# Mamba, Fourier and top-2 mixture-of-experts image block

A Trainium2 kernel in raw Bass, and a series of changes to it. Each change is traced through the code, then its result is given.

The kernel processes 128 images in 8 blocks of 16, and each engine runs its own `Fori(0, NBLK)` loop. `sp` loads `xin` and stores `outT`; `dve` builds `tokT` in four steps; `pe` transposes and multiplies into the eight PSUM banks of `ps`; `act` copies results out and applies table functions; `pool` does elementwise work on SBUF tensors. In the middle of a block, 48 states run through a two-slot pipeline. For each state `pe` spreads B and C into `psB` and `psC`, `act` makes `a` and `m`, `dve` makes `dBu`, `q` and the scan `xs`, `pool` multiplies `q` and `xs` into `z`, and `pe` accumulates `z` into `psY`. All order between engines comes from counting semaphores, some of which `pool` raises with start-up memsets, one for each of the two slots.

## The inputs

The reference program's inputs, by name, type and shape:

~~~text
x: float32 [128, 64, 64, 4]
cls_tok: float32 [1, 1, 64]
L0_tok_W: float32 [128, 4]
L0_tok_b: float32 [128]
L0_attn_ln1_g: float32 [64]
L0_attn_ln1_b: float32 [64]
L0_attn_mln_g: float32 [64]
L0_attn_mln_b: float32 [64]
L0_attn_w_in: float32 [64, 256]
L0_attn_conv_w: float32 [4, 128]
L0_attn_conv_b: float32 [128]
L0_attn_w_xproj: float32 [128, 100]
L0_attn_w_dt: float32 [4, 128]
L0_attn_b_dt: float32 [128]
L0_attn_A_log: float32 [128, 48]
L0_attn_D: float32 [128]
L0_attn_w_out: float32 [128, 64]
L0_attn_ln2_g: float32 [64]
L0_attn_ln2_b: float32 [64]
L0_attn_fc1_w: float32 [64, 128]
L0_attn_bn1_s: float32 [128]
L0_attn_bn1_b: float32 [128]
L0_attn_Wr: float32 [128, 128]
L0_attn_Wi: float32 [128, 128]
L0_attn_rb: float32 [128]
L0_attn_ib: float32 [128]
L0_attn_fc2_w: float32 [128, 64]
L0_attn_bn2_s: float32 [64]
L0_attn_bn2_b: float32 [64]
L0_ffn_router_w: float32 [8, 64]
L0_ffn_w1: float32 [8, 64, 64]
L0_ffn_b1: float32 [8, 64]
L0_ffn_w2: float32 [8, 64, 64]
L0_ffn_b2: float32 [8, 64]
~~~

## The kernel

This version passes the check below.

~~~python
from contextlib import ExitStack
import concourse.bass as bass
from concourse import mybir
F32 = mybir.dt.float32
BF16 = mybir.dt.bfloat16
ALU = mybir.AluOpType
ACT = mybir.ActivationFunctionType
AX_X = mybir.AxisListType.X
NIMG, GRID, CH = 128, 64, 64
NF = 4
L = GRID + 1
DIN = 2 * CH
DTR, DST, DCONV = CH // 16, 48, 4
NE = 8
NFREQ = L // 2 + 1
BI = 16
HI = BI // 2
NBLK = NIMG // BI
T = BI * L
TH = HI * L
Q = T // 4
IQ = BI // 4
NG, GR = 3, 16
BANK = 512
HALF_LN = 13.815510557964274
PACK = dict(
    tok=(NF + 1, 128), ident=(128, 128), center=(128, 128), avg=(128, 128), w_in=(256, 128), conv_w=(DCONV, 128),
    conv_b=(1, 128), b_dt=(1, 128), D=(1, 128), rb=(1, 128), ib=(1, 128), ln1_g=(1, 128), ln1_b=(1, 128),
    mln_g=(1, 128), mln_b=(1, 128), ln2_g=(1, 128), ln2_b=(1, 128), bn2_s=(1, 128), bn2_b=(1, 128), cls=(1, 128),
    b1=(4, 128), A_log=(DST, 128), w_dtr=(DTR, 128), w_bc=(NG * 96, 128), w_dt=(128, DTR), onehot=(32, 96),
    w_out=(CH, 128), fc1=(128, 128), bn1_s=(128, 128), bn1_b=(BANK, 1), Wr=(128, 128), Wi=(128, 128),
    fc2=(CH, 128), dft=(2 * NFREQ, L), idft=(L, 2 * NFREQ), router=(NE, 128), w1=(4 * 128, 128), w2=(4 * CH, 128),
    b2=(CH, NE), pick=(4 * 128, NE), rank=(NE, 128))
PACK_AT = {}
_at = 0
for _name, (_w, _) in PACK.items():
    PACK_AT[_name] = _at
    _at += _w
PACK_COLS = _at
def build(nc, x, packed, out):
    with ExitStack() as ctx:
        def sb(name, shape, dt=F32):
            return ctx.enter_context(nc.sbuf_tensor(name, shape, dt))
        def sem(name):
            return ctx.enter_context(nc.semaphore(name))
        pack = sb("pack", [128, PACK_COLS])
        def w(name):
            cols, rows = PACK[name]
            return pack[0:rows, PACK_AT[name]:PACK_AT[name] + cols]
        eps_col = sb("eps_col", [128, 4])
        mean_h = sb("mean_h", [128, 128])
        tokw = sb("tokw", [128, NF + 1])
        Aneg = sb("Aneg", [128, DST])
        Ahalf = sb("Ahalf", [128, DST])
        Aexp = sb("Aexp", [128, DST])
        half_ident = sb("half_ident", [128, 128])
        diagD = sb("diagD", [128, 128])
        diag_conv = sb("diag_conv", [128, DCONV, 128])
        conv_bh = sb("conv_bh", [128, 1])
        w_out_half = sb("w_out_half", [128, CH])
        fc1s = sb("fc1s", [128, 128])
        negWi = sb("negWi", [128, 128])
        sel = sb("sel", [96, 32, 128], BF16)
        ones_row = sb("ones_row", [1, L])
        not_last = sb("not_last", [128, BI, L])
        xin = sb("xin", [128, 4, 2, CH * NF])
        tokT = sb("tokT", [128, 2 * 4, CH])
        H = sb("H", [128, TH])
        ln_sq = sb("ln_sq", [128, TH])
        ln_r = sb("ln_r", [128, TH])
        ln_y = sb("ln_y", [128, TH])
        x0 = sb("x0", [128, TH])
        h1 = sb("h1", [128, TH])
        h2 = sb("h2", [128, TH])
        xm_pad = sb("xm_pad", [128, BI, L + DCONV - 1])
        th = sb("th", [128, T])
        gate2 = sb("gate2", [128, T])
        vh = sb("vh", [128, T])
        u = sb("u", [128, T])
        dts = sb("dts", [DTR, T])
        s_relu = sb("s_relu", [128, T])
        s_abs = sb("s_abs", [128, T])
        s_exp = sb("s_exp", [128, T])
        s_log = sb("s_log", [128, T])
        delta = sb("delta", [128, T + 1])
        dsum = sb("dsum", [128, T])
        du = sb("du", [128, T])
        pf = sb("pf", [64, NG, T])
        rest = sb("rest", [64, T])
        stack = sb("stack", [96, NG, T], BF16)
        a = sb("a", [128, 2, BI, L])
        m = sb("m", [128, 2, T])
        dBu = sb("dBu", [128, 2, T])
        q = sb("q", [128, 2, T])
        xs = sb("xs", [128, 2, T])
        z = sb("z", [128, 2, T])
        yg = s_relu
        x1 = h1
        h3 = h2
        def whole(t3d):
            return t3d[:, :, :].rearrange("p a b -> p (a b)")
        fT = whole(q)[0:L, 0:4 * BANK]
        ri = whole(xs)[:, 0:BI * 2 * NFREQ].rearrange("p (b c) -> p b c", b=4)
        xx = whole(m)[:, 0:BI * 2 * NFREQ].rearrange("p (e f) -> p e f", e=BI)
        gmat = whole(m)[0:2 * NFREQ, BI * 2 * NFREQ:BI * 2 * NFREQ + 2 * BANK]
        hx = sb("hx", [128, TH])
        ff = sb("ff", [128, TH])
        hA = sb("hA", [128, TH])
        xf = sb("xf", [128, TH])
        lg = sb("lg", [L, BI, NE])
        lg2 = sb("lg2", [L, BI, NE])
        eq = sb("eq", [L, BI, NE])
        key = sb("key", [L, BI, NE])
        oh1 = sb("oh1", [L, BI, NE])
        oh2 = sb("oh2", [L, BI, NE])
        stat = sb("stat", [L, 8, BI])
        comb = sb("comb", [L, BI, NE])
        combT = th[0:NE, :]
        hid = z[:, 0, :].rearrange("p (k c) -> p k c", k=2)
        gated = z[:, 1, :].rearrange("p (k c) -> p k c", k=2)
        fin = vh[:, 0:TH]
        outT = sb("outT", [L, HI, 2, CH])
        ps = ctx.enter_context(nc.psum_tensor("ps", [128, 8, BANK], F32))
        flat = ps[:, :, :].rearrange("p b c -> p (b c)")
        Y0, B0, C0 = 0, 3 * BANK, 3 * BANK + T
        psY, psB, psC = (flat[:, o:o + T] for o in (Y0, B0, C0))
        def pieces(start):
            o = start
            while o < start + T:
                e = min(start + T, (o // BANK + 1) * BANK)
                yield o, o - start, e - o
                o = e
        def quarters(t2d):
            return t2d.rearrange("p (k c) -> p k c", c=Q)
        names = """packed_in x_in prep_wait prepped memset_done tok_mean tokw_ready A_exp tok_step h_turned h_ready
            ln_centered ln_squared ln_var ln_log ln_rstd ln_scaled ln_done xm_ready res_ready xm_padded res_tanh
            gate_ready conv_ready conv_tanh conv_half u_ready dt_ready dts_ready v_ready soft_relu soft_abs soft_exp
            soft_log soft_step du_ready dsum_ready bc_ready bc_copied split_step
            a_ready m_ready BC_ready dBu_ready x_done q_done z_done y_added
            yg_ready proj_ready x1_ready f_ready fT_ready dft_ready ri_ready mix_ready xx_ready fc2_ready gmat_ready
            ff_ready ff_scaled hx_ready hA_ready hx2_ready logits_ready route_step pair_exp comb_turned combT_ready
            hid_ready hid_done bcast_ready gated_ready acc_done fin_ready out_turned outT_ready out_stored"""
        s = {n: sem(n) for n in names.split()}
        NPREP = 12
        NBUF = 2
        LNS = 5
        RS = 19
        MS = 8
        x_v = x.rearrange("(n h k e) i j f -> n (e i) k h (j f)", n=NBLK, h=2, k=4)
        out_v = out.rearrange("(n h e) l c -> n h l e c", n=NBLK, h=2)
        block = ctx.enter_context(nc.Block())
        @block.sync
        def _(sp):
            sp.dma_start(pack[:, :], packed).then_inc(s["packed_in"], 16)
            with sp.Fori(0, NBLK) as i:
                sp.wait_ge(s["tok_step"], i * 4)
                for h in range(2):
                    sp.dma_start(xin[:, :, h, :], x_v[i, :, :, h, :]).then_inc(s["x_in"], 16)
                sp.wait_ge(s["outT_ready"], i + 1)
                for h in range(2):
                    sp.dma_start(out_v[i, h], outT[:, :, h, :]).then_inc(s["out_stored"], 16)
            sp.wait_ge(s["out_stored"], 32 * NBLK)
        @block.gpsimd
        def _(pool):
            for k, v in enumerate((1e-5, 1e-3, 1.0, HALF_LN)):
                pool.memset(eps_col[:, k:k + 1], v).then_inc(s["memset_done"], 1)
            pool.memset(mean_h[:, :], 1.0 / 128).then_inc(s["memset_done"], 1)
            pool.memset(ones_row[:, :], 1.0).then_inc(s["memset_done"], 1)
            pool.memset(delta[:, T:T + 1], 0.0).then_inc(s["memset_done"], 1)
            pool.memset(xm_pad[:, :, 0:DCONV - 1], 0.0).then_inc(s["memset_done"], 1)
            pool.memset(not_last[:, :, 0:L - 1], 1.0).then_inc(s["memset_done"], 1)
            pool.memset(not_last[:, :, L - 1:L], 0.0).then_inc(s["memset_done"], 1)
            for p in range(NBUF):
                pool.memset(a[:, p, :, 0:1], 0.0).then_inc(s["x_done"], 1)
                pool.memset(m[:, p, 0:1], 0.0).then_inc(s["q_done"], 1)
                pool.memset(xs[:, p, 0:1], 0.0).then_inc(s["z_done"], 1)
                pool.memset(z[:, p, 0:1], 0.0).then_inc(s["y_added"], 1)
            with pool.Fori(0, NBLK) as i:
                pool.wait_ge(s["soft_step"], i * 4 + 1)
                pool.tensor_tensor(s_abs[:, :], s_exp[:, :], s_abs[:, :], ALU.subtract).then_inc(s["soft_step"], 1)
                pool.wait_ge(s["soft_step"], i * 4 + 2)
                pool.wait_ge(s["soft_log"], i + 1)
                pool.tensor_tensor(s_log[:, :], s_abs[:, :], s_log[:, :], ALU.add).then_inc(s["soft_step"], 1)
                pool.wait_ge(s["soft_step"], i * 4 + 3)
                pool.tensor_tensor(delta[:, 0:T], s_log[:, :], s_relu[:, :], ALU.add).then_inc(s["soft_step"], 1)
                pool.wait_ge(s["soft_step"], i * 4 + 4)
                pool.tensor_tensor(du[:, :], delta[:, 0:T], u[:, :], ALU.mult).then_inc(s["du_ready"], 1)
                for g in range(NG):
                    pool.wait_ge(s["bc_copied"], (i * NG + g + 1) * 2)
                    pool.tensor_tensor(rest[:, :], pf[:, g, :], stack[0:64, g, :], ALU.subtract)\
                        .then_inc(s["split_step"], 1)
                    pool.wait_ge(s["split_step"], (i * NG + g) * 3 + 1)
                    pool.tensor_tensor(stack[0:64, g, :], pf[:, g, :], stack[0:64, g, :], ALU.subtract)\
                        .then_inc(s["split_step"], 1)
                    pool.wait_ge(s["split_step"], (i * NG + g) * 3 + 2)
                    pool.tensor_tensor(stack[0:32, g, :], rest[0:32, :], stack[0:32, g, :], ALU.subtract)\
                        .then_inc(s["split_step"], 1)
                    if g < NG - 1:
                        pool.wait_ge(s["split_step"], (i * NG + g) * 3 + 3)
                with pool.Fori(0, DST // 2) as j:
                    for p in range(2):
                        n = i * DST + j * 2 + p
                        pool.wait_ge(s["x_done"], n + 1 + NBUF)
                        pool.wait_ge(s["q_done"], n + 1 + NBUF)
                        pool.wait_ge(s["y_added"], n + 1)
                        pool.tensor_tensor(z[:, p, :], q[:, p, :], xs[:, p, :], ALU.mult)\
                            .then_inc(s["z_done"], 1)
                pool.wait_ge(s["x1_ready"], i + 1)
                pool.tensor_tensor(hx[:, :], H[:, :], x1[:, :], ALU.add).then_inc(s["hx_ready"], 1)
                pool.wait_ge(s["hA_ready"], i + 1)
                pool.wait_ge(s["ln_done"], i * LNS + 5)
                pool.tensor_tensor(hx[:, :], hA[:, :], xf[:, :], ALU.add).then_inc(s["hx2_ready"], 1)
        @block.scalar
        def _(act):
            act.wait_ge(s["packed_in"], 16)
            act.activation(Aexp[:, :], w("A_log"), ACT.Exp).then_inc(s["A_exp"], 1)
            act.wait_ge(s["tok_mean"], 1)
            act.activation(tokw[:, :], ps[:, 0, 0:NF + 1], ACT.Copy).then_inc(s["tokw_ready"], 1)
            act.wait_ge(s["memset_done"], 10)
            act.wait_ge(s["prepped"], NPREP)
            def layer_norm(i, k, eps):
                n = i * LNS + k + 1
                act.wait_ge(s["ln_centered"], n)
                act.activation(ln_sq[:, :].rearrange("p (b c) -> p b c", c=Q), ps[:, 0:2, 0:Q], ACT.Square)\
                    .then_inc(s["ln_squared"], 1)
                act.wait_ge(s["ln_var"], n)
                act.activation(ln_r[:, :].rearrange("p (b c) -> p b c", c=Q), ps[:, 2:4, 0:Q], ACT.Ln,
                               bias=eps_col[:, eps:eps + 1]).then_inc(s["ln_log"], 1)
                act.wait_ge(s["ln_log"], n)
                act.activation(ln_r[:, :], ln_r[:, :], ACT.Exp, scale=-0.5).then_inc(s["ln_rstd"], 1)
            with act.Fori(0, NBLK) as i:
                act.wait_ge(s["h_turned"], i + 1)
                Hv = H[:, :].rearrange("p (e l) -> p e l", l=L)
                act.activation(Hv[:, :, 1:L], ps[:, 0, :].rearrange("p (e l) -> p e l", l=GRID), ACT.Copy)\
                    .then_inc(s["h_ready"], 1)
                for k in range(3):
                    layer_norm(i, k, 0 if k == 0 else 1)
                act.wait_ge(s["xm_ready"], i + 1)
                act.activation(xm_pad[:, :, DCONV - 1:].rearrange("p (k e) l -> p k e l", e=IQ),
                               ps[:, 0:4, 0:Q].rearrange("p k (e l) -> p k e l", l=L), ACT.Copy)\
                    .then_inc(s["xm_padded"], 1)
                act.wait_ge(s["res_ready"], i + 1)
                act.activation(quarters(th[:, :]), ps[:, 4:8, 0:Q], ACT.Tanh, scale=0.5).then_inc(s["res_tanh"], 1)
                act.wait_ge(s["conv_ready"], i + 1)
                act.activation(quarters(vh[:, :]), ps[:, 0:4, 0:Q], ACT.Identity, bias=conv_bh[:, :], scale=0.5)\
                    .then_inc(s["conv_half"], 1)
                act.wait_ge(s["gate_ready"], i + 1)
                act.activation(quarters(th[:, :]), ps[:, 0:4, 0:Q], ACT.Tanh, bias=conv_bh[:, :], scale=0.5)\
                    .then_inc(s["conv_tanh"], 1)
                act.wait_ge(s["dt_ready"], i + 1)
                act.activation(quarters(dts[:, :]), ps[0:DTR, 4:8, 0:Q], ACT.Copy).then_inc(s["dts_ready"], 1)
                act.wait_ge(s["v_ready"], i + 1)
                act.activation(quarters(s_abs[:, :]), ps[:, 0:4, 0:Q], ACT.Abs, bias=w("b_dt")).then_inc(s["soft_abs"], 1)
                act.activation(quarters(s_relu[:, :]), ps[:, 0:4, 0:Q], ACT.Relu, bias=w("b_dt"))\
                    .then_inc(s["soft_relu"], 1)
                act.wait_ge(s["soft_abs"], i + 1)
                act.activation(s_exp[:, :], s_abs[:, :], ACT.Exp, scale=-1.0).then_inc(s["soft_exp"], 1)
                act.wait_ge(s["soft_exp"], i + 1)
                act.activation(s_log[:, :], s_exp[:, :], ACT.Ln, bias=eps_col[:, 2:3]).then_inc(s["soft_log"], 1)
                for g in range(NG):
                    b = 4 if g % 2 == 0 else 0
                    act.wait_ge(s["bc_ready"], i * NG + g + 1)
                    act.activation(quarters(stack[:, g, :]), ps[0:96, b:b + 4, 0:Q], ACT.Copy)\
                        .then_inc(s["bc_copied"], 1)
                    act.activation(quarters(pf[:, g, :]), ps[0:64, b:b + 4, 0:Q], ACT.Copy)\
                        .then_inc(s["bc_copied"], 1)
                act.wait_ge(s["soft_step"], i * 4 + 4)
                act.wait_ge(s["dsum_ready"], i + 1)
                dv = delta[:, 0:T].rearrange("p (e l) -> p e l", l=L)
                with act.Fori(0, DST // 2) as j:
                    for p in range(2):
                        n = i * DST + j * 2 + p
                        col = bass.ds(j * 2 + p, 1)
                        act.wait_ge(s["x_done"], n + 1)
                        act.activation(a[:, p, :, 1:L], dv[:, :, 1:L], ACT.Exp, scale=Aneg[:, col])\
                            .then_inc(s["a_ready"], 1)
                        act.wait_ge(s["q_done"], n + 1)
                        act.activation(m[:, p, :], dsum[:, :], ACT.Tanh, scale=Ahalf[:, col],
                                       bias=eps_col[:, 3:4]).then_inc(s["m_ready"], 1)
                layer_norm(i, 3, 1)
                act.wait_ge(s["f_ready"], i + 1)
                act.activation(fT[:, :].rearrange("p (b c) -> p b c", c=BANK), ps[0:L, 0:4, :], ACT.Relu)\
                    .then_inc(s["fT_ready"], 1)
                act.wait_ge(s["dft_ready"], i + 1)
                act.activation(ri[:, :, :], ps[:, 4:8, 0:4 * 2 * NFREQ], ACT.Copy).then_inc(s["ri_ready"], 1)
                act.wait_ge(s["mix_ready"], i + 1)
                for c, bias in ((0, "rb"), (1, "ib")):
                    act.activation(xx[:, :, c * NFREQ:(c + 1) * NFREQ].rearrange("p (b e) f -> p b e f", b=2),
                                   ps[:, 2 * c:2 * c + 2, 0:8 * NFREQ].rearrange("p b (e f) -> p b e f", f=NFREQ),
                                   ACT.Relu, bias=w(bias)).then_inc(s["xx_ready"], 1)
                act.wait_ge(s["fc2_ready"], i + 1)
                act.activation(gmat[:, :].rearrange("p (b c) -> p b c", c=BANK), ps[0:2 * NFREQ, 4:6, :], ACT.Copy)\
                    .then_inc(s["gmat_ready"], 1)
                layer_norm(i, 4, 0)
                act.wait_ge(s["route_step"], i * RS + 13)
                act.activation(stat[:, 5, :], stat[:, 4, :], ACT.Exp).then_inc(s["pair_exp"], 1)
                act.wait_ge(s["comb_turned"], i + 1)
                act.activation(quarters(combT[:, :]), ps[0:NE, 4:8, 0:Q], ACT.Copy).then_inc(s["combT_ready"], 1)
                for st in range(MS):
                    k, p = st // 2, st % 2
                    act.wait_ge(s["hid_ready"], i * MS + st + 1)
                    if st >= 2:
                        act.wait_ge(s["gated_ready"], i * MS + st - 1)
                    act.activation(hid[:, p, :].rearrange("p (b c) -> p b c", c=Q), ps[:, 2 * p:2 * p + 2, 0:Q],
                                   ACT.Gelu, bias=w("b1")[:, k:k + 1]).then_inc(s["hid_done"], 1)
                act.wait_ge(s["out_turned"], i + 1)
                act.wait_ge(s["out_stored"], 32 * i)
                act.activation(outT[:, :, :, :].rearrange("p (b e) h c -> p b (e h c)", b=2), ps[0:L, 0:2, :], ACT.Copy)\
                    .then_inc(s["outT_ready"], 1)
        @block.vector
        def _(dve):
            dve.wait_ge(s["packed_in"], 16)
            dve.wait_ge(s["A_exp"], 1)
            dve.tensor_scalar(Aneg[:, :], Aexp[:, :], -1.0, None, ALU.mult).then_inc(s["prepped"], 1)
            dve.tensor_scalar(Ahalf[:, :], Aexp[:, :], -0.5, None, ALU.mult).then_inc(s["prepped"], 1)
            dve.tensor_scalar(half_ident[:, :], w("ident"), 0.5, None, ALU.mult).then_inc(s["prepped"], 1)
            dve.tensor_scalar(diagD[:, :], w("ident"), w("D"), None, ALU.mult).then_inc(s["prepped"], 1)
            for k in range(DCONV):
                dve.tensor_scalar(diag_conv[:, k, :], w("ident"), w("conv_w")[:, k:k + 1], None, ALU.mult)\
                    .then_inc(s["prepped"], 1)
            dve.tensor_scalar(conv_bh[:, :], w("conv_b"), 0.5, None, ALU.mult).then_inc(s["prepped"], 1)
            dve.tensor_scalar(w_out_half[:, :], w("w_out"), 0.5, None, ALU.mult).then_inc(s["prepped"], 1)
            dve.tensor_tensor(fc1s[:, :], w("fc1"), w("bn1_s"), ALU.mult).then_inc(s["prepped"], 1)
            dve.tensor_scalar(negWi[:, :], w("Wi"), -1.0, None, ALU.mult).then_inc(s["prepped"], 1)
            Hv = H[:, :].rearrange("p (e l) -> p e l", l=L)
            dve.tensor_copy(Hv[:, :, 0:1], w("cls").unsqueeze(2).to_broadcast([128, HI, 1])).then_inc(s["prep_wait"], 1)
            dve.tensor_copy(sel[:, :, :], w("onehot").unsqueeze(2).to_broadcast([96, 32, 128]))\
                .then_inc(s["prep_wait"], 1)
            dve.wait_ge(s["tokw_ready"], 1)
            dve.wait_ge(s["memset_done"], 10)
            def two(t2d):
                return t2d.rearrange("p (b c) -> p b c", c=Q)
            def layer_norm(i, k, dst, g=None, b=None, affine=0):
                dve.wait_ge(s["ln_rstd"], i * LNS + k + 1)
                c = ps[:, 0:2, 0:Q]
                if g is None:
                    dve.tensor_tensor(two(dst[:, :]), c, two(ln_r[:, :]), ALU.mult).then_inc(s["ln_done"], 1)
                    return
                dve.scalar_tensor_tensor(two(ln_y[:, :]), c, w(g), two(ln_r[:, :]), ALU.mult, ALU.mult)\
                    .then_inc(s["ln_scaled"], 1)
                dve.wait_ge(s["ln_scaled"], i * 3 + affine + 1)
                dve.tensor_scalar(dst[:, :], ln_y[:, :], w(b), None, ALU.add).then_inc(s["ln_done"], 1)
            with dve.Fori(0, NBLK) as i:
                dve.wait_ge(s["x_in"], i * 32 + 32)
                xv = xin[:, :, :, :].rearrange("p k h (j f) -> p (k h) j f", f=NF)
                dve.tensor_scalar(tokT[:, :, :], xv[:, :, :, 0], tokw[:, 0:1], tokw[:, NF:NF + 1], ALU.mult, ALU.add)\
                    .then_inc(s["tok_step"], 1)
                for f in range(1, NF):
                    dve.wait_ge(s["tok_step"], i * 4 + f)
                    dve.scalar_tensor_tensor(tokT[:, :, :], xv[:, :, :, f], tokw[:, f:f + 1], tokT[:, :, :],
                                             ALU.mult, ALU.add).then_inc(s["tok_step"], 1)
                layer_norm(i, 0, x0)
                layer_norm(i, 1, h1, "ln1_g", "ln1_b", 0)
                layer_norm(i, 2, h2, "mln_g", "mln_b", 1)
                dve.wait_ge(s["res_tanh"], i + 1)
                dve.scalar_tensor_tensor(quarters(gate2[:, :]), quarters(th[:, :]), 1.0, ps[:, 4:8, 0:Q],
                                         ALU.add, ALU.mult).then_inc(s["gate_ready"], 1)
                dve.wait_ge(s["conv_tanh"], i + 1)
                dve.wait_ge(s["conv_half"], i + 1)
                dve.scalar_tensor_tensor(u[:, :], th[:, :], 1.0, vh[:, :], ALU.add, ALU.mult).then_inc(s["u_ready"], 1)
                dve.wait_ge(s["soft_exp"], i + 1)
                dve.tensor_scalar(s_abs[:, :], s_exp[:, :], 1.0, -1.0, ALU.add, ALU.add).then_inc(s["soft_step"], 1)
                dve.wait_ge(s["soft_step"], i * 4 + 4)
                keep = not_last[:, :, :].rearrange("p e l -> p (e l)")
                dve.tensor_tensor_scan(dsum[:, ::-1], delta[:, T:0:-1], keep[:, ::-1], 0.0, ALU.add, ALU.mult)\
                    .then_inc(s["dsum_ready"], 1)
                with dve.Fori(0, DST // 2) as j:
                    for p in range(2):
                        n = i * DST + j * 2 + p
                        dve.wait_ge(s["du_ready"], i + 1)
                        dve.wait_ge(s["BC_ready"], n + 1)
                        dve.wait_ge(s["x_done"], n + 1)
                        dve.tensor_tensor(dBu[:, p, :], psB, du[:, :], ALU.mult).then_inc(s["dBu_ready"], 1)
                        dve.wait_ge(s["m_ready"], n + 1)
                        dve.wait_ge(s["z_done"], n + 1)
                        dve.scalar_tensor_tensor(q[:, p, :], m[:, p, :], 1.0, psC, ALU.add, ALU.mult)\
                            .then_inc(s["q_done"], 1)
                        dve.wait_ge(s["a_ready"], n + 1)
                        dve.wait_ge(s["dBu_ready"], n + 1)
                        dve.tensor_tensor_scan(xs[:, p, :], a[:, p, :, :].rearrange("p e l -> p (e l)"), dBu[:, p, :], 0.0,
                                               ALU.mult, ALU.add).then_inc(s["x_done"], 1)
                dve.wait_ge(s["y_added"], (i + 1) * DST + NBUF)
                dve.tensor_tensor(yg[:, :], psY, gate2[:, :], ALU.mult).then_inc(s["yg_ready"], 1)
                dve.wait_ge(s["proj_ready"], i + 1)
                dve.tensor_tensor(two(x1[:, :]), ps[:, 3:5, 0:Q], two(x0[:, :]), ALU.add).then_inc(s["x1_ready"], 1)
                layer_norm(i, 3, h3, "ln2_g", "ln2_b", 2)
                dve.wait_ge(s["ff_ready"], i + 1)
                dve.tensor_scalar(two(ff[:, :]), ps[:, 0:2, 0:Q], w("bn2_s"), w("bn2_b"), ALU.mult, ALU.add)\
                    .then_inc(s["ff_scaled"], 1)
                dve.wait_ge(s["ff_scaled"], i + 1)
                dve.wait_ge(s["hx_ready"], i + 1)
                dve.tensor_tensor(hA[:, :], ff[:, :], hx[:, :], ALU.add).then_inc(s["hA_ready"], 1)
                layer_norm(i, 4, xf)
                def wide(k):
                    return stat[:, k, :].unsqueeze(2).to_broadcast([L, BI, NE])
                step = [0]
                def then(ins):
                    step[0] += 1
                    ins.then_inc(s["route_step"], 1)
                    dve.wait_ge(s["route_step"], i * RS + step[0])
                rank = w("rank")[0:L, :].unsqueeze(1).to_broadcast([L, BI, NE])
                dve.wait_ge(s["logits_ready"], i + 1)
                then(dve.tensor_copy(lg[:, :, :].rearrange("p (h e) x -> p h (e x)", h=2), ps[0:L, 4:6, 0:HI * NE]))
                then(dve.tensor_reduce(stat[:, 0, :], lg[:, :, :], AX_X, ALU.max))
                then(dve.tensor_tensor(eq[:, :, :], lg[:, :, :], wide(0), ALU.is_equal))
                then(dve.tensor_tensor(key[:, :, :], eq[:, :, :], rank, ALU.mult))
                then(dve.tensor_reduce(stat[:, 1, :], key[:, :, :], AX_X, ALU.max))
                then(dve.tensor_tensor(oh1[:, :, :], key[:, :, :], wide(1), ALU.is_equal))
                then(dve.scalar_tensor_tensor(lg2[:, :, :], oh1[:, :, :], -1e30, lg[:, :, :], ALU.mult, ALU.add))
                then(dve.tensor_reduce(stat[:, 2, :], lg2[:, :, :], AX_X, ALU.max))
                then(dve.tensor_tensor(eq[:, :, :], lg2[:, :, :], wide(2), ALU.is_equal))
                then(dve.tensor_tensor(key[:, :, :], eq[:, :, :], rank, ALU.mult))
                then(dve.tensor_reduce(stat[:, 3, :], key[:, :, :], AX_X, ALU.max))
                then(dve.tensor_tensor(oh2[:, :, :], key[:, :, :], wide(3), ALU.is_equal))
                then(dve.tensor_tensor(stat[:, 4, :], stat[:, 2, :], stat[:, 0, :], ALU.subtract))
                dve.wait_ge(s["pair_exp"], i + 1)
                then(dve.tensor_scalar(stat[:, 6, :], stat[:, 5, :], 1.0, None, ALU.add))
                then(dve.reciprocal(stat[:, 6, :], stat[:, 6, :]))
                then(dve.tensor_tensor(stat[:, 7, :], stat[:, 5, :], stat[:, 6, :], ALU.mult))
                then(dve.tensor_tensor(oh1[:, :, :], oh1[:, :, :], wide(6), ALU.mult))
                then(dve.tensor_tensor(oh2[:, :, :], oh2[:, :, :], wide(7), ALU.mult))
                then(dve.tensor_tensor(comb[:, :, :], oh1[:, :, :], oh2[:, :, :], ALU.add))
                for st in range(MS):
                    p = st % 2
                    n = i * MS + st
                    dve.wait_ge(s["hid_done"], n + 1)
                    dve.wait_ge(s["bcast_ready"], n + 1)
                    if st >= 2:
                        dve.wait_ge(s["acc_done"], n - 1)
                    dve.tensor_tensor(two(gated[:, p, :]), ps[:, 6:8, 0:Q], two(hid[:, p, :]), ALU.mult)\
                        .then_inc(s["gated_ready"], 1)
                dve.wait_ge(s["acc_done"], i * MS + MS)
                dve.wait_ge(s["hx2_ready"], i + 1)
                dve.tensor_tensor(two(fin[:, :]), ps[:, 4:6, 0:Q], two(hx[:, :]), ALU.add).then_inc(s["fin_ready"], 1)
        @block.tensor
        def _(pe):
            def mm(o, lhsT, rhs, start=True, stop=True):
                return pe.matmul(o, lhsT, rhs, start=start, stop=stop, skip_group_check=True)
            pe.wait_ge(s["packed_in"], 16)
            pe.wait_ge(s["memset_done"], 10)
            mm(ps[:, 0, 0:NF + 1], mean_h[:, :], w("tok")).then_inc(s["tok_mean"], 1)
            pe.wait_ge(s["prepped"], NPREP)
            pe.wait_ge(s["prep_wait"], 2)
            pe.wait_ge(s["tokw_ready"], 1)
            def layer_norm(src):
                def part(i, k):
                    for b in range(2):
                        last = mm(ps[:, b, 0:Q], w("center"), src[:, b * Q:(b + 1) * Q])
                    last.then_inc(s["ln_centered"], 1)
                    pe.wait_ge(s["ln_squared"], i * LNS + k + 1)
                    for b in range(2):
                        last = mm(ps[:, 2 + b, 0:Q], w("avg"), ln_sq[:, b * Q:(b + 1) * Q])
                    last.then_inc(s["ln_var"], 1)
                return part
            def lo(h):
                return slice(CH * h, CH * h + CH)
            with pe.Fori(0, NBLK) as i:
                pe.wait_ge(s["tok_step"], i * 4 + 4)
                pe.wait_ge(s["outT_ready"], i)
                tv = tokT[:, :, :].rearrange("p (k h) j -> p k (h j)", h=2)
                for k in range(4):
                    last = pe.transpose(ps[:, 0, k * 128:(k + 1) * 128], tv[:, k, :], w("ident"))
                last.then_inc(s["h_turned"], 1)
                pe.wait_ge(s["h_ready"], i + 1)
                layer_norm(H)(i, 0)
                pe.wait_ge(s["ln_done"], i * LNS + 1)
                layer_norm(x0)(i, 1)
                pe.wait_ge(s["ln_done"], i * LNS + 2)
                layer_norm(h1)(i, 2)
                pe.wait_ge(s["ln_done"], i * LNS + 3)
                for c, name in ((0, "xm_ready"), (1, "res_ready")):
                    for k in range(4):
                        h = k // 2
                        last = mm(ps[:, 4 * c + k, 0:Q], w("w_in")[lo(h), c * 128:(c + 1) * 128],
                                  h2[lo(h), (k % 2) * Q:(k % 2 + 1) * Q])
                    last.then_inc(s[name], 1)
                pe.wait_ge(s["xm_padded"], i + 1)
                for k in range(4):
                    for tap in range(DCONV):
                        last = mm(ps[:, k, 0:Q], diag_conv[:, tap, :], xm_pad[:, k * IQ:(k + 1) * IQ, tap:tap + L],
                                  start=(tap == 0), stop=(tap == DCONV - 1))
                last.then_inc(s["conv_ready"], 1)
                pe.wait_ge(s["u_ready"], i + 1)
                for k in range(4):
                    last = mm(ps[0:DTR, 4 + k, 0:Q], w("w_dtr"), u[:, k * Q:(k + 1) * Q])
                last.then_inc(s["dt_ready"], 1)
                pe.wait_ge(s["dts_ready"], i + 1)
                for k in range(4):
                    last = mm(ps[:, k, 0:Q], w("w_dt"), dts[:, k * Q:(k + 1) * Q])
                last.then_inc(s["v_ready"], 1)
                for g in range(NG):
                    b = 4 if g % 2 == 0 else 0
                    if g == 1:
                        pe.wait_ge(s["soft_abs"], i + 1)
                        pe.wait_ge(s["soft_relu"], i + 1)
                    if g == 2:
                        pe.wait_ge(s["bc_copied"], i * NG * 2 + 2)
                    for k in range(4):
                        last = mm(ps[0:96, b + k, 0:Q], w("w_bc")[:, g * 96:(g + 1) * 96], u[:, k * Q:(k + 1) * Q])
                    last.then_inc(s["bc_ready"], 1)
                pe.wait_ge(s["bc_copied"], i * NG * 2 + 6)
                pe.wait_ge(s["split_step"], (i + 1) * NG * 3)
                for o, t, c in pieces(Y0):
                    mm(flat[:, o:o + c], diagD[:, :], u[:, t:t + c], stop=False)
                def spread(n, g, r):
                    pe.wait_ge(s["q_done"], n + NBUF)
                    for o, t, c in pieces(B0):
                        last = mm(flat[:, o:o + c], sel[:, bass.ds(r, 1), :].rearrange("p a b -> p (a b)"),
                                  stack[:, g, t:t + c])
                    for o, t, c in pieces(C0):
                        last = mm(flat[:, o:o + c], sel[:, bass.ds(GR + r, 1), :].rearrange("p a b -> p (a b)"),
                                  stack[:, g, t:t + c])
                    last.then_inc(s["BC_ready"], 1)
                def add_up(n, p):
                    pe.wait_ge(s["z_done"], n + 1 + NBUF)
                    for o, t, c in pieces(Y0):
                        last = mm(flat[:, o:o + c], half_ident[:, :], z[:, p, t:t + c], start=False, stop=False)
                    last.then_inc(s["y_added"], 1)
                spread(i * DST, 0, 0)
                for g in range(NG):
                    with pe.Fori(0, GR // 2 - 1) as j:
                        for p in range(2):
                            n = i * DST + g * GR + j * 2 + p
                            spread(n + 1, g, j * 2 + p + 1)
                            add_up(n, p)
                    n = i * DST + g * GR + GR - 2
                    spread(n + 1, g, GR - 1)
                    add_up(n, 0)
                    if g < NG - 1:
                        spread(n + 2, g + 1, 0)
                    add_up(n + 1, 1)
                pe.wait_ge(s["yg_ready"], i + 1)
                for h in range(2):
                    for b in range(2):
                        last = mm(ps[lo(h), 3 + b, 0:Q], w_out_half[:, :], yg[:, h * TH + b * Q:h * TH + (b + 1) * Q])
                last.then_inc(s["proj_ready"], 1)
                pe.wait_ge(s["x1_ready"], i + 1)
                layer_norm(x1)(i, 3)
                pe.wait_ge(s["ln_done"], i * LNS + 4)
                for b in range(4):
                    mm(ps[0:L, b, :], ones_row[:, :], w("bn1_b"), stop=False)
                    for e in range(IQ):
                        img = b * IQ + e
                        h, t = img // HI, (img % HI) * L
                        last = mm(ps[0:L, b, e * 128:(e + 1) * 128], h3[lo(h), t:t + L], fc1s[lo(h), :], start=False)
                last.then_inc(s["f_ready"], 1)
                pe.wait_ge(s["fT_ready"], i + 1)
                F2 = 2 * NFREQ
                for img in range(BI):
                    last = mm(ps[:, 4 + img // IQ, (img % IQ) * F2:(img % IQ + 1) * F2],
                              fT[:, img * 128:(img + 1) * 128], w("dft"))
                last.then_inc(s["dft_ready"], 1)
                pe.wait_ge(s["ri_ready"], i + 1)
                for c, (wre, wim) in enumerate(((w("Wr"), negWi[:, :]), (w("Wi"), w("Wr")))):
                    for b in range(2):
                        part = ri[:, 2 * b:2 * b + 2, :].rearrange("p b (e f) -> p (b e) f", f=F2)
                        mm(ps[:, 2 * c + b, 0:8 * NFREQ], wre, part[:, :, 0:NFREQ], stop=False)
                        last = mm(ps[:, 2 * c + b, 0:8 * NFREQ], wim, part[:, :, NFREQ:F2], start=False)
                last.then_inc(s["mix_ready"], 1)
                pe.wait_ge(s["xx_ready"], i * 2 + 2)
                for img in range(BI):
                    h, e = img // HI, img % HI
                    last = mm(ps[0:F2, 4 + e // 4, (e % 4) * 128 + h * CH:(e % 4) * 128 + (h + 1) * CH],
                              xx[:, img, :], w("fc2"))
                last.then_inc(s["fc2_ready"], 1)
                pe.wait_ge(s["gmat_ready"], i + 1)
                for e in range(HI):
                    last = mm(ps[:, e // 4, (e % 4) * L:(e % 4 + 1) * L], gmat[:, e * 128:(e + 1) * 128], w("idft"))
                last.then_inc(s["ff_ready"], 1)
                pe.wait_ge(s["hA_ready"], i + 1)
                layer_norm(hA)(i, 4)
                pe.wait_ge(s["ln_done"], i * LNS + 5)
                for img in range(BI):
                    h, t = img // HI, (img % HI) * L
                    last = mm(ps[0:L, 4 + h, (img % HI) * NE:(img % HI + 1) * NE], xf[lo(h), t:t + L], w("router")[lo(h), :])
                last.then_inc(s["logits_ready"], 1)
                pe.wait_ge(s["route_step"], (i + 1) * RS)
                for img in range(BI):
                    last = pe.transpose(ps[0:NE, 4 + img // IQ, (img % IQ) * L:(img % IQ + 1) * L], comb[:, img, :],
                                        w("ident")[0:L, 0:L])
                last.then_inc(s["comb_turned"], 1)
                pe.wait_ge(s["combT_ready"], i + 1)
                for h in range(2):
                    for b in range(2):
                        mm(ps[lo(h), 4 + b, 0:Q], w("b2"), combT[:, h * TH + b * Q:h * TH + (b + 1) * Q], stop=False)
                def hidden(st):
                    k, h = st // 2, st % 2
                    if st >= 2:
                        pe.wait_ge(s["hid_done"], i * MS + st - 1)
                    for b in range(2):
                        last = mm(ps[:, 2 * (st % 2) + b, 0:Q], w("w1")[lo(h), k * 128:(k + 1) * 128],
                                  xf[lo(h), b * Q:(b + 1) * Q])
                    last.then_inc(s["hid_ready"], 1)
                def spread_weights(st):
                    k, h = st // 2, st % 2
                    if st >= 1:
                        pe.wait_ge(s["gated_ready"], i * MS + st)
                    for b in range(2):
                        last = mm(ps[:, 6 + b, 0:Q], w("pick")[:, k * 128:(k + 1) * 128],
                                  combT[:, h * TH + b * Q:h * TH + (b + 1) * Q])
                    last.then_inc(s["bcast_ready"], 1)
                hidden(0)
                spread_weights(0)
                for st in range(MS):
                    k, h = st // 2, st % 2
                    if st + 1 < MS:
                        hidden(st + 1)
                        spread_weights(st + 1)
                    pe.wait_ge(s["gated_ready"], i * MS + st + 1)
                    for b in range(2):
                        last = mm(ps[lo(h), 4 + b, 0:Q], w("w2")[:, k * CH:(k + 1) * CH],
                                  gated[:, st % 2, b * Q:(b + 1) * Q], start=False, stop=(st >= MS - 2))
                    last.then_inc(s["acc_done"], 1)
                pe.wait_ge(s["fin_ready"], i + 1)
                for e in range(HI):
                    last = pe.transpose(ps[0:L, e // 4, (e % 4) * 128:(e % 4 + 1) * 128], fin[:, e * L:(e + 1) * L],
                                        w("ident"))
                last.then_inc(s["out_turned"], 1)
def host_pack(inp):
    import numpy as np
    def twice(v):
        return np.concatenate([v, v], axis=0)
    def col(name):
        return np.reshape(inp[name], (-1, 1))
    ident = np.eye(128, dtype=np.float32)
    block_avg = np.kron(np.eye(2), np.full((CH, CH), 1.0 / CH)).astype(np.float32)
    l, f = np.arange(L)[:, None], np.arange(NFREQ)[None, :]
    ang = 2 * np.pi * ((l * f) % L) / L
    dft = np.concatenate([np.cos(ang), -np.sin(ang)], axis=1) / np.sqrt(L)
    weight = np.where(f == 0, 1.0, 2.0)
    idft = np.concatenate([weight * np.cos(ang), -weight * np.sin(ang)], axis=1).T / np.sqrt(L)
    pick = np.kron(np.eye(NE), np.ones((1, CH)))
    A = "L0_attn_"
    w_bc = inp[A + "w_xproj"]
    groups = []
    for g in range(NG):
        b = w_bc[:, DTR + g * GR:DTR + (g + 1) * GR]
        c = w_bc[:, DTR + DST + g * GR:DTR + DST + (g + 1) * GR]
        groups += [b, c] * 3
    w1 = inp["L0_ffn_w1"].reshape(4, 2, CH, CH).transpose(2, 0, 1, 3).reshape(CH, 4 * 128)
    w2 = inp["L0_ffn_w2"].reshape(4, 2, CH, CH).transpose(1, 2, 0, 3).reshape(128, 4 * CH)
    parts = dict(
        tok=np.concatenate([inp["L0_tok_W"], col("L0_tok_b")], axis=1), ident=ident, center=ident - block_avg,
        avg=block_avg, w_in=twice(inp[A + "w_in"]), conv_w=inp[A + "conv_w"].T, conv_b=col(A + "conv_b"),
        b_dt=col(A + "b_dt"), D=col(A + "D"), rb=col(A + "rb"), ib=col(A + "ib"), cls=twice(col("cls_tok")),
        b1=inp["L0_ffn_b1"].reshape(4, 128).T, A_log=inp[A + "A_log"], w_dtr=w_bc[:, 0:DTR],
        w_bc=np.concatenate(groups, axis=1), w_dt=inp[A + "w_dt"], onehot=np.tile(np.eye(32), (3, 1)),
        w_out=inp[A + "w_out"], fc1=twice(inp[A + "fc1_w"]), bn1_s=np.broadcast_to(inp[A + "bn1_s"], (128, 128)),
        bn1_b=np.tile(inp[A + "bn1_b"], 4)[None], Wr=inp[A + "Wr"], Wi=inp[A + "Wi"], fc2=inp[A + "fc2_w"],
        dft=dft, idft=idft, router=twice(inp["L0_ffn_router_w"].T), w1=twice(w1), w2=w2, b2=inp["L0_ffn_b2"],
        pick=pick, rank=np.broadcast_to(NE - np.arange(NE), (128, NE)))
    for name in ("ln1_g", "ln1_b", "mln_g", "mln_b", "ln2_g", "ln2_b", "bn2_s", "bn2_b"):
        parts[name] = twice(col(A + name))
    packed = np.zeros((128, PACK_COLS), np.float32)
    for name, (cols, rows) in PACK.items():
        packed[0:rows, PACK_AT[name]:PACK_AT[name] + cols] = parts[name]
    return packed
def kernel(**inputs):
    import numpy as _np
    import concourse.bacc as _bacc
    from concourse import mybir as _mybir
    from concourse.bass_utils import run_bass_kernel_spmd as _run
    inp = {k: _np.asarray(v) for k, v in inputs.items()}
    arrays = {"x_dram": _np.ascontiguousarray(inp["x"]), "packed_dram": host_pack(inp)}
    nc = _bacc.Bacc("TRN2", target_bir_lowering=False, num_devices=1)
    x, packed = (nc.dram_tensor(k, v.shape, _mybir.dt.from_np(v.dtype), kind="ExternalInput").ap()
                 for k, v in arrays.items())
    out = nc.dram_tensor("out_dram", (NIMG, L, CH), F32, kind="ExternalOutput").ap()
    build(nc, x, packed, out)
    r = _run(nc, [arrays], core_ids=[0])
    return r.results[0]["out_dram"]
~~~

## The check

Each version is built for the chip and then run in the instruction-level simulator with its race detector on. The run must end, and the outputs must be finite and agree with the reference within bounds. A version can fail by a data race (a PSUM bank conflict among them), a semaphore race, a deadlock, NaN or inf, wrong values, a read of memory that it has not written, or a refusal by the build. The simulator fills memory that was never written with NaN and refuses most reads of bytes that still belong to an earlier tile.

## Change 1, to the kernel above

~~~diff
--- before.py
+++ after.py
@@ -153,13 +153,13 @@
         def _(sp):
             sp.dma_start(pack[:, :], packed).then_inc(s["packed_in"], 16)
             with sp.Fori(0, NBLK) as i:
-                sp.wait_ge(s["tok_step"], i * 4)
+                sp.wait_ge(s["tok_step"], i * 4 + 1)
                 for h in range(2):
                     sp.dma_start(xin[:, :, h, :], x_v[i, :, :, h, :]).then_inc(s["x_in"], 16)
-                sp.wait_ge(s["outT_ready"], i + 1)
+                sp.wait_ge(s["outT_ready"], i + 2)
                 for h in range(2):
                     sp.dma_start(out_v[i, h], outT[:, :, h, :]).then_inc(s["out_stored"], 16)
-            sp.wait_ge(s["out_stored"], 32 * NBLK)
+            sp.wait_ge(s["out_stored"], 32 * NBLK + 1)
         @block.gpsimd
         def _(pool):
             for k, v in enumerate((1e-5, 1e-3, 1.0, HALF_LN)):
@@ -170,6 +170,9 @@
             pool.memset(xm_pad[:, :, 0:DCONV - 1], 0.0).then_inc(s["memset_done"], 1)
             pool.memset(not_last[:, :, 0:L - 1], 1.0).then_inc(s["memset_done"], 1)
             pool.memset(not_last[:, :, L - 1:L], 0.0).then_inc(s["memset_done"], 1)
+            pool.memset(tokT[:, 0, 0:1], 0.0).then_inc(s["tok_step"], 1)
+            pool.memset(outT[:, 0, 0, 0:1], 0.0).then_inc(s["outT_ready"], 1)
+            pool.memset(outT[:, 0, 0, 1:2], 0.0).then_inc(s["out_stored"], 1)
             for p in range(NBUF):
                 pool.memset(a[:, p, :, 0:1], 0.0).then_inc(s["x_done"], 1)
                 pool.memset(m[:, p, 0:1], 0.0).then_inc(s["q_done"], 1)
@@ -304,7 +307,7 @@
                     act.activation(hid[:, p, :].rearrange("p (b c) -> p b c", c=Q), ps[:, 2 * p:2 * p + 2, 0:Q],
                                    ACT.Gelu, bias=w("b1")[:, k:k + 1]).then_inc(s["hid_done"], 1)
                 act.wait_ge(s["out_turned"], i + 1)
-                act.wait_ge(s["out_stored"], 32 * i)
+                act.wait_ge(s["out_stored"], 32 * i + 1)
                 act.activation(outT[:, :, :, :].rearrange("p (b e) h c -> p b (e h c)", b=2), ps[0:L, 0:2, :], ACT.Copy)\
                     .then_inc(s["outT_ready"], 1)
         @block.vector
@@ -346,7 +349,7 @@
                 dve.tensor_scalar(tokT[:, :, :], xv[:, :, :, 0], tokw[:, 0:1], tokw[:, NF:NF + 1], ALU.mult, ALU.add)\
                     .then_inc(s["tok_step"], 1)
                 for f in range(1, NF):
-                    dve.wait_ge(s["tok_step"], i * 4 + f)
+                    dve.wait_ge(s["tok_step"], i * 4 + f + 1)
                     dve.scalar_tensor_tensor(tokT[:, :, :], xv[:, :, :, f], tokw[:, f:f + 1], tokT[:, :, :],
                                              ALU.mult, ALU.add).then_inc(s["tok_step"], 1)
                 layer_norm(i, 0, x0)
@@ -455,8 +458,8 @@
             def lo(h):
                 return slice(CH * h, CH * h + CH)
             with pe.Fori(0, NBLK) as i:
-                pe.wait_ge(s["tok_step"], i * 4 + 4)
-                pe.wait_ge(s["outT_ready"], i)
+                pe.wait_ge(s["tok_step"], i * 4 + 5)
+                pe.wait_ge(s["outT_ready"], i + 1)
                 tv = tokT[:, :, :].rearrange("p (k h) j -> p k (h j)", h=2)
                 for k in range(4):
                     last = pe.transpose(ps[:, 0, k * 128:(k + 1) * 128], tv[:, k, :], w("ident"))
~~~

The change adds three `pool.memset` calls that raise `tok_step`, `outT_ready` and `out_stored` by one each, and adds one to the waits on them. Two things are to be checked: whether every wait on `tok_step`, `outT_ready` and `out_stored` still stands for the same finished work, and whether the memsets of `tokT` and `outT` are ordered before the first `dve` and `act` writes of those bytes.

`tok_step` receives 1 from the memset of `tokT` and 4 from `dve` per block. The waits `i * 4 + 1` in `sp`, `i * 4 + f + 1` in `dve` and `i * 4 + 5` in `pe` therefore mean the memset plus 4i, 4i + f and 4i + 4 finished steps. `outT_ready` receives 1, then one per block: `i + 2` in `sp` covers the copy of block i, and `i + 1` in `pe` covers that of block i - 1. `out_stored` receives 1 and 32 per block, so `32 * i + 1` in `act` covers every store issued so far, and the closing wait is 257.

The first load needs `tok_step` at 1, and no `dve` step runs before `x_in` reaches 32, so that 1 is the memset of `tokT`. In block 0 `pe` waits for `outT_ready` at 1, and `act` copies only after `pe` raises `out_turned`, so the first `outT` memset is done. `act` also waits for `out_stored` at 1. Stores need `outT_ready` at 2, which includes this very copy, so only the second `outT` memset can supply that 1.

Verdict: it passes the check.

Result: the version passed the check.

## Change 2, to the kernel above

~~~diff
--- before.py
+++ after.py
@@ -503,7 +503,7 @@
                 for o, t, c in pieces(Y0):
                     mm(flat[:, o:o + c], diagD[:, :], u[:, t:t + c], stop=False)
                 def spread(n, g, r):
-                    pe.wait_ge(s["q_done"], n + NBUF)
+                    pe.wait_ge(s["x_done"], n + NBUF)
                     for o, t, c in pieces(B0):
                         last = mm(flat[:, o:o + c], sel[:, bass.ds(r, 1), :].rearrange("p a b -> p (a b)"),
                                   stack[:, g, t:t + c])
~~~

The change makes `spread` wait for `x_done` instead of `q_done`, at the same count `n + NBUF`. Two things are to be checked: whether `x_done` at that count means that `dve` has finished reading `psB` and `psC` for the previous state, and whether that count can be reached without any work that itself waits for this `spread` or a later `pe` instruction.

`x_done` starts with two memsets, `pool.memset(a[:, p, :, 0:1], 0.0)`, and then gains one per scan. At `n + NBUF` the scan of state n - 1 is complete. That scan follows `dve.wait_ge(s["dBu_ready"], n + 1)` for its own state, so the multiply that reads `psB` has finished. The `q` instruction that reads `psC` stands ahead of the scan in the `dve` queue, and the Trainium skill's page "PSUM — Partial Sum Buffer" calls VectorE's queue strict FIFO. Both reads lie behind the count.

The scan of state n - 1 needs `spread(n - 1, ...)`, already issued by `pe`, and `a`, which waits for the scan of state n - 3. The `q` ahead of it needs `m`, which waits for `q` of n - 3, and `z_done` at n, which is `z` of n - 3. That `z` waits for `y_added` at n - 2: two memsets and the `add_up` calls through n - 5. Before `spread(n, ...)`, `pe` has issued `add_up` through n - 2. For state 0 of block 0 the two memsets meet the wait. No link needs this `spread` or a later `pe` instruction.

Verdict: it passes the check.

Result: the version passed the check.

## Change 3, on top of change 1

~~~diff
--- before.py
+++ after.py
@@ -349,7 +349,7 @@
                 dve.tensor_scalar(tokT[:, :, :], xv[:, :, :, 0], tokw[:, 0:1], tokw[:, NF:NF + 1], ALU.mult, ALU.add)\
                     .then_inc(s["tok_step"], 1)
                 for f in range(1, NF):
-                    dve.wait_ge(s["tok_step"], i * 4 + f + 1)
+                    dve.wait_ge(s["tok_step"], i * 4 + f)
                     dve.scalar_tensor_tensor(tokT[:, :, :], xv[:, :, :, f], tokw[:, f:f + 1], tokT[:, :, :],
                                              ALU.mult, ALU.add).then_inc(s["tok_step"], 1)
                 layer_norm(i, 0, x0)
~~~

The change lowers by one the count of `tok_step` for which `dve` waits before each `scalar_tensor_tensor` into `tokT`. Two things are to be checked: whether each `scalar_tensor_tensor` reads `tokT` only after the previous step's write has completed, and whether the counts of `tok_step` for which `pe` and `sp` wait still mean that the `dve` steps they depend on are complete.

`tok_step` holds 1 from the memset of `tokT` before any `dve` step, because `sp` waits for `i * 4 + 1` before loading `xin` and the first `dve` step waits for `x_in`. In block 0 with `f` at 1, `dve.wait_ge(s["tok_step"], i * 4 + f)` asks for 1, which the memset alone has supplied. The `tensor_scalar` that first fills `tokT` need not have completed, yet the `scalar_tensor_tensor` behind it reads all of `tokT`. In every block, 4i + f counts the memset, 4i old steps and only f - 1 steps of this block, so each read is one write short. The Trainium skill's page "VectorE: DVE Perf Modes" states that the DRAIN does not make a same-engine read after write safe.

`pe` waits for `i * 4 + 5`, the memset and all 4(i + 1) steps. `sp` waits for `i * 4 + 1`, the memset and 4i steps. Those two counts still stand for complete steps, so the fault is inside `dve`: the second step reads `tokT` unordered against the first step's write.

Verdict: it fails with a data race.

Result: the version failed with a data race.

~~~text
RaceCondition: Single-core race (core 0)
READ(tokT) without proper synchronization with prior op WRITE(tokT) which is DVE instruction #15, but this READ is only synchronized with DVE instructions through #0.
Prior Instruction I-468 : DVE TensorScalarPtr wait:S[x_in]>=R[DVE_tmp_465] out=[dt.float32@tokT_set:[[512, 128], [1, 512]]] in=[dt.float32@xin_set:[[2048, 128], [4, 512]], dt.float32@tokw_set:[[5, 128], [1, 1]], dt.float32@tokw_set+4:[[5, 128], [1, 1]]] op0=AluOpType.mult reverse0=False op1=AluOpType.add reverse1=False apply_transpose=False is_tensor_scalar_addr=False is_scalar_tensor_tensor=False is_tensor_tensor_scan=False negate_second_output=False  update:S[tok_step]++1
[cut]
~~~

## Change 4, on top of change 1

~~~diff
--- before.py
+++ after.py
@@ -458,8 +458,8 @@
             def lo(h):
                 return slice(CH * h, CH * h + CH)
             with pe.Fori(0, NBLK) as i:
-                pe.wait_ge(s["tok_step"], i * 4 + 5)
-                pe.wait_ge(s["outT_ready"], i + 1)
+                pe.wait_ge(s["tok_step"], i * 4 + 4)
+                pe.wait_ge(s["outT_ready"], i)
                 tv = tokT[:, :, :].rearrange("p (k h) j -> p k (h j)", h=2)
                 for k in range(4):
                     last = pe.transpose(ps[:, 0, k * 128:(k + 1) * 128], tv[:, k, :], w("ident"))
~~~

The change lowers by one the counts of `tok_step` and `outT_ready` for which `pe` waits at the top of each block. Two things are to be checked: whether the transposes read `tokT` only after the block's fourth `dve` step has completed, and whether they write `ps[:, 0, :]` only after `act` has finished copying the previous block's output from there into `outT`.

`tok_step` counts 1 from the memset of `tokT` and 4 from the `dve` steps of each block. `pe.wait_ge(s["tok_step"], i * 4 + 4)` in block 0 is met by the memset and three steps. The fourth step, the `scalar_tensor_tensor` with `f` at 3, itself waits for `i * 4 + f + 1`, which is also 4. One count thus releases both the `dve` instruction that rewrites all of `tokT` and the first `pe.transpose`, which reads `tv[:, 0, :]` from it. In block 0 `pe.wait_ge(s["outT_ready"], i)` asks for 0 and adds no order. The transpose's read races with the fourth step's write.

`outT_ready` counts 1 from a memset and one per `act` copy. In block 1 `pe` asks for 1, which the memset alone gives, so this wait no longer covers the copy that reads `ps[0:L, 0:2, :]` for block 0. That order still holds by another path: `sp` waits for `outT_ready` at 2 before it loads block 1, and the `tok_step` count of 8 for which `pe` waits includes `dve` steps that wait for that load. The fault is the race on `tokT`, at the first transposes of block 0.

Verdict: it fails with a data race.

Result: the version failed with a data race.

~~~text
RaceCondition: Single-core race (core 0)
READ(tokT) without proper synchronization with prior op WRITE(tokT) which is DVE instruction #18, but this READ is only synchronized with DVE instructions through #17.
Prior Instruction I-482 : DVE TensorScalarPtr wait:S[tok_step]>=R[DVE_tmp_479] out=[dt.float32@tokT_set:[[512, 128], [1, 512]]] in=[dt.float32@xin_set+3:[[2048, 128], [4, 512]], dt.float32@tokw_set+3:[[5, 128], [1, 1]], dt.float32@tokT_set:[[512, 128], [1, 512]]] op0=AluOpType.mult reverse0=False op1=AluOpType.add reverse1=False apply_transpose=False is_tensor_scalar_addr=False is_scalar_tensor_tensor=True is_tensor_tensor_scan=False negate_second_output=False  update:S[tok_step]++1
[cut]
~~~

## Change 5, on top of change 1

~~~diff
--- before.py
+++ after.py
@@ -520,18 +520,18 @@
                         last = mm(flat[:, o:o + c], half_ident[:, :], z[:, p, t:t + c], start=False, stop=False)
                     last.then_inc(s["y_added"], 1)
                 spread(i * DST, 0, 0)
+                spread(i * DST + 1, 0, 1)
                 for g in range(NG):
                     with pe.Fori(0, GR // 2 - 1) as j:
                         for p in range(2):
                             n = i * DST + g * GR + j * 2 + p
-                            spread(n + 1, g, j * 2 + p + 1)
+                            spread(n + 2, g, j * 2 + p + 2)
                             add_up(n, p)
-                    n = i * DST + g * GR + GR - 2
-                    spread(n + 1, g, GR - 1)
-                    add_up(n, 0)
-                    if g < NG - 1:
-                        spread(n + 2, g + 1, 0)
-                    add_up(n + 1, 1)
+                    for p in range(2):
+                        n = i * DST + g * GR + GR - 2 + p
+                        if g < NG - 1:
+                            spread(n + 2, g + 1, p)
+                        add_up(n, p)
                 pe.wait_ge(s["yg_ready"], i + 1)
                 for h in range(2):
                     for b in range(2):
~~~

The change issues two `spread` calls before the state loop and then runs `spread(n + 2, ...)` ahead of `add_up(n, p)`, with the group tail rewritten to match. Two things are to be checked: whether the `q_done` wait in `spread` for state `n + 2` can be met before `add_up(n, p)` is issued, and whether every state gets exactly one `spread`, in order, with its own `g` and `r`.

`spread(n + 2, ...)` waits for `q_done` at `n + 2 + NBUF`: two memsets and `q` through state n + 1. That `q` needs `z_done` at n + 2, and `add_up(n - 1, ...)`, issued earlier, already waited for exactly n + 2; for n = 0 the memsets give 2. It also needs `spread(n + 1, ...)`, issued earlier, `m`, which waits for `q` of n - 1, and the scans ahead of it, whose `a` waits for scans two states back. `z` of n - 1 waits for `y_added` at n, meaning `add_up` through n - 3, also issued earlier. Nothing needs `add_up(n, p)`.

The two opening calls spread states 0 and 1. Each group's loop makes 7 trips of 2 and spreads its states 2 to 15 with `r = j * 2 + p + 2`. The tail calls `spread(n + 2, g + 1, p)` for n at 14 and 15, which are states 0 and 1 of the next group, and the last group skips it. That is 2 + 14 + 2 + 14 + 2 + 14 = 48, in order, one `BC_ready` each. `add_up` runs 14 + 2 times per group, each with its own parity `p`.

Verdict: it passes the check.

Result: the version passed the check.
